# A change to a kernel

A Trainium2 kernel in raw Bass. Each change is traced through the code before it is run; then its result is given, and at the end why.

## The inputs

The reference program's inputs, by name, type and shape:

~~~text
L0_attn_x: float32 [2, 1024, 128]
L0_attn_ln_w: float32 [128]
L0_attn_ln_b: float32 [128]
L0_attn_qkv_w: float32 [384, 128]
L0_attn_qkv_b: float32 [384]
L0_attn_out_w: float32 [128, 128]
L0_attn_out_b: float32 [128]
L0_ffn_gate_w: float32 [128, 64]
L0_ffn_gate_b: float32 [64]
L0_ffn_w1: float32 [64, 128, 512]
L0_ffn_b1: float32 [64, 512]
L0_ffn_w2: float32 [64, 512, 128]
L0_ffn_b2: float32 [64, 128]
L1_attn_W_rvk: float32 [384, 128]
L1_attn_W_out: float32 [128, 128]
L1_attn_time_decay: float32 [128]
L1_attn_time_first: float32 [128]
L1_ffn_Wg: float32 [128, 8]
L1_ffn_W1: float32 [8, 128, 256]
L1_ffn_b1: float32 [8, 256]
L1_ffn_W2: float32 [8, 256, 128]
L1_ffn_b2: float32 [8, 128]
~~~

## The kernel

This version passes the check below. Parts that the changes do not touch are left out, as marked.

~~~python
from contextlib import ExitStack
import concourse.bass as bass
from concourse import mybir
ALU = mybir.AluOpType
ACT = mybir.ActivationFunctionType
AX = mybir.AxisListType.X
F32 = mybir.dt.float32
F16 = mybir.dt.float16
BF16 = mybir.dt.bfloat16
U32 = mybir.dt.uint32
I32 = mybir.dt.int32
P = 128
D = 128
# ... lines 14 to 16 left out
def build(nc, x_d, ln_w_d, ln_b_d, qkv_w_d, qkv_b_d, out_w_d, out_b_d, gate_w_d, gate_b_d, w1_d, b1_d, w2_d, b2_d,
          rvk_w_d, rout_w_d, decay_d, first_d, wg_d, mw1_d, mb1_d, mw2_d, mb2_d, out_d):
    B, N, _ = x_d.shape
    T = B * N
    NT = T // P
    CH = 4
    NC = NT // CH
    BLK = CH * P
# ... lines 25 to 30 left out
    E0, TOPK, CAP, H0 = w1_d.shape[0], 3, 64, w1_d.shape[2]
    SLOTS = E0 * CAP
    NPAIR = E0 // 2
# ... lines 34 to 36 left out
    SCALE = float(HD) ** 0.5
    RING = 4
    ROUNDS = NPAIR // RING
    EARLY = N // BLK
# ... lines 41 to 44 left out
    MOE_END = MOE_FROM + ROUND_TILES * ROUNDS
    def moe_step(n):
        return divmod(n - MOE_FROM, ROUND_TILES) if MOE_FROM <= n < MOE_END else (None, None)
    DOWN = {MOE_FROM + ROUND_TILES * (G + 1) + 2: G for G in range(ROUNDS)}
# ... lines 49 to 52 left out
    TOKENS = {tokens_tile(g): g for g in range(1, NG)}
    def tokens_issued(n):
        return sum(1 for at in TOKENS if at < n)
    def downs_issued(n):
        return sum(1 for at in DOWN if at + 1 < n)
    LATE = (9, 17, 22, 25, 27, 29, 30)
    MIXED = (94, 109, 111, 112, 120, 125)
    PAIRED = LATE + MIXED + tuple(range(MOE_FROM, MOE_END)) + (MOE_END + 2, MOE_END + 3)
# ... lines 61 to 67 stand in the diff
        def sem(name):
            return ctx.enter_context(nc.semaphore(name))
        RA = sb("region_a", [P, 11776])
        RB = sb("region_b", [P, 20480])
        def carve(region, at, words, dt=F32):
            v = region[:, at:at + words]
            return v if dt == F32 else v.bitcast(dt)
        X = carve(RA, 0, 2048).rearrange("p (t d) -> p t d", d=D)
        QKA = carve(RA, 2048, 4096).rearrange("p (s t d) -> p s t d", s=2, d=D)
        KS = carve(RA, 6144, 1024, F16).rearrange("p (n w d) -> p n w d", w=4, d=HD)
        QS = carve(RA, 7168, 1024, F16).rearrange("p (n w d) -> p n w d", w=4, d=HD)
        LG = carve(RA, 8192, 1024).rearrange("p (t e) -> p t e", e=E0)
# ... lines 80 to 86 stand in the diff
        b1_rows = carve(RA, 2048, 512)[0:E0].rearrange("e (m c) -> e c m", c=HC0)
        b1_cols = carve(RA, RW * 3 + 2048, HC0 * E0).rearrange("p (c e) -> p c e", e=E0)
        ring_b2 = carve(RA, 0, RW * RING).rearrange("p (i w) -> p i w", i=RING)[:, :, 2560:2688]
        ring_in = [carve(RA, RW * i + 2688, 128) for i in range(RING)]
        MW1 = carve(RA, 0, 2048).rearrange("p (e h) -> p e h", e=E1)
        MW2 = carve(RA, 2048, 2048).rearrange("p (e c d) -> p e c d", e=E1, d=D)
        KT = carve(RB, 0, 4096, F16).rearrange("p (g n) -> p g n", g=NHG)
        QT = carve(RB, 4096, 4096, F16).rearrange("p (g n) -> p g n", g=NHG)
        VA = carve(RB, 8192, 4096).rearrange("p (t h w) -> p t h w", h=HEADS, w=VW)
        PR = carve(RB, 12288, 8192).rearrange("p (a j n) -> p a j n", a=PBUF, j=HG)
        HN = carve(RB, 12288, 2048).rearrange("p (t d) -> p t d", d=D)
        XNT = carve(RB, 14336, 1024).rearrange("p (a n) -> p a n", a=2)
        HT = carve(RB, 15360, 1024).rearrange("p (a n) -> p a n", a=2)
        TMPs = [TMP, carve(RB, 16384, 1024)]
        KSs = [KS, carve(RB, 17408, 1024, F16).rearrange("p (n w d) -> p n w d", w=4, d=HD)]
        QSs = [QS, carve(RB, 18432, 1024, F16).rearrange("p (n w d) -> p n w d", w=4, d=HD)]
        WL1 = carve(RB, 19456, 512).rearrange("p (j n) -> p j n", n=P)
        HS = carve(RB, 14336, 2048).rearrange("p (a c n) -> p a c n", a=2, c=HC1)
        wkv = [carve(RA, 4096 + 512 * i, 512) for i in range(14)]
        KX, VX, ER, D1, D2, PM, F1, F2, EV, NU, DE, T1, RWa, RWb = wkv
        RWT = [RWa, RWb]
        BASE = sb("base", [P, NT, D])
        XN = sb("xn", [P, NT, D])
        ident = sb("ident", [P, P])
        ident16 = sb("ident16", [P, P], F16)
        before = sb("before", [P, P], BF16)
        ones = sb("ones", [P, P], BF16)
        iota_e = sb("iota_e", [P, E0])
# ... lines 115 to 119 left out
        qkv_b = sb("qkv_b", [P, 3 * D])
        gate_w = sb("gate_w", [P, 2, E0])
        gate_b = sb("gate_b", [P, E0])
        out_b = sb("out_b", [P, D])
        WG = sb("wg", [P, E1])
        MB2 = sb("mb2", [E1, D])
# ... lines 126 to 132 left out
        NB = sb("shift2", [P, NT])
        EPS = sb("eps", [P, 1])
        NQ = sb("norm2", [P, 128])
        NS = sb("norm", [P, 128])
        MX = sb("top", [P, NT, 8])
        IX = sb("top_i", [P, NT, 8], U32)
        IXF = sb("top_if", [P, NT, TOPK])
        GE = sb("gates", [P, NT, TOPK])
# ... lines 141 to 150 stand in the diff
        OTs = sb("av_out", [P, 2, BLK])
        STG = sb("x1_rows", [P, 2560])
        HB = sb("h_rows", [P, RING, H0])
        MIO = sb("slots_io", [P, 2 * RING * P])
        BT = MIO[:, 0:RING * P]
        HTS = XN[:].rearrange("p (i t) d -> p i (t d)", i=RING)
        Y = MIO[:, RING * P:2 * RING * P].rearrange("p (i d) -> p i d", d=D)
        y_even, y_odd = XN[:].rearrange("p t d -> p (t d)")[:, 0:CH * TOPK * D], sb("y_rows", [P, CH * TOPK * D])[:]
        YGS = [r.rearrange("p (t k d) -> p t k d", k=TOPK, d=D) for r in (y_even, y_odd)]
        KSL = sb("k_split", [P, 1024])
        NL = sb("norms_late", [P, NC - EARLY, 128])
        def halves(words):
            return words.bitcast(F16).rearrange("p (n w d) -> p n w d", w=4, d=HD)
# ... lines 164 to 166 left out
        XN2 = carve(STG, 0, 512).rearrange("p (t d) -> p t d", d=D)
        XN2T = carve(STG, 512, 2048).rearrange("p (c n) -> p c n", c=NC)
        GTT = XN[:].rearrange("p t d -> p (t d)")[:, CH * TOPK * D:CH * TOPK * D + BLK]
        OTT = KSL[:, 0:BLK]
# ... lines 171 to 174 left out
        I8 = sb("i8", [P, CH, 8], U32)
# ... lines 176 to 181 left out
        PP, AA, BB = (HB[:].rearrange("p i n -> p (i n)")[:, (BLK + 1) * i:(BLK + 1) * (i + 1)] for i in range(3))
        NEGW = sb("neg_w", [P, 1])
        ps = [ctx.enter_context(nc.psum_tensor(f"bank{i}", [P, 512], F32)) if i > 3 else None for i in range(8)]
        S = ctx.enter_context(nc.psum_tensor("scores", [P, HG, 512], F32))
        for i in range(4):
            ps[i] = S[:, i]
        AV = ps[4]
        DECAY, FIRST, LNW, LNB, VB = (COL[:, 16 + i:17 + i] for i in range(5))
        names = """w_in c_in l1_in mw_in y_out const_ready xn_out base_done pool_chain dve_chain
# ... lines 191 to 197 stand in the diff
        x_in = [sem(f"x_in{c}") for c in range(NC)]
        ring_in_a = [sem(f"ring_a{i}") for i in range(RING)]
        ring_in_b = [sem(f"ring_b{i}") for i in range(RING)]
        ring_in_x = [sem(f"ring_x{i}") for i in range(RING)]
        gathered = [sem(f"gathered{c}") for c in range(NC)]
        out_done = [sem(f"out_done{i}") for i in range(2)]
        def chain(eng, name):
            count = [0]
            def link(ins):
                count[0] += 1
                ins.then_inc(s[name], 1)
                eng.wait_ge(s[name], count[0])
# ... lines 210 to 212 left out
        def _(sp):
            for c in range(NC):
                sp.dma_start(X[:, CH * c:CH * c + CH, :], x_v[:, CH * c:CH * c + CH, :]).then_inc(x_in[c], 16)
            sp.dma_start(WL[:, 3], out_w_d).then_inc(s["w_in"], 16)
            sp.dma_start(qkv_b[:], qkv_b_d.partition_broadcast(P)).then_inc(s["c_in"], 16)
            for h in range(2):
                sp.dma_start(gate_w[:, h], gate_w_d).then_inc(s["c_in"], 16)
            sp.dma_start(gate_b[:], gate_b_d.partition_broadcast(P)).then_inc(s["c_in"], 16)
            sp.dma_start(out_b[:], out_b_d.partition_broadcast(P)).then_inc(s["c_in"], 16)
            for dst, src in ((WL1[:, 0:3], rvk_w_d.rearrange("(j p) d -> p j d", p=P)), (WL1[:, 3], rout_w_d),
                             (SMALL[0:16], mb1_d.rearrange("e (c p) -> (e c) p", p=P)),
                             (SMALL[16:17], decay_d.unsqueeze(0)), (SMALL[17:18], first_d.unsqueeze(0))):
                sp.dma_start(dst, src).then_inc(s["w1_in"], 16)
# ... lines 226 to 231 stand in the diff
            def load_down(m, i):
                sp.dma_start(ring_w2[i].rearrange("p e c d -> p e (c d)"),
                             w2_d[2 * m:2 * m + 2].rearrange("e (p c) d -> p e (c d)", c=HC0)).then_inc(ring_in_b[i], 16)
            def load_shifts(G):
                for e in range(2):
                    first = 2 * RING * G + e
                    sp.dma_start(ring_b2[CAP * e:CAP * e + CAP], b2_d[first:first + 2 * RING - 1:2].partition_broadcast(CAP)
                                 ).then_inc(s["b2_in"], 16)
            sp.wait_ge(s["inverted"], 1)
            sp.wait_ge(s["base_done"], 2 * NC)
            sp.wait_ge(s["late_split"], 2 * (NC - EARLY))
            sp.dma_start(b1_rows.rearrange("e c m -> e m c"), b1_d.rearrange("e (m c) -> e m c", c=HC0)).then_inc(s["b1_in"], 16)
# ... lines 244 to 247 left out
            load_shifts(0)
            for G in range(ROUNDS):
                if G + 1 < ROUNDS:
                    for i in range(RING):
                        sp.wait_ge(s["h_sb"], RING * G + (i + 1))
                        load_up(RING * (G + 1) + i, i)
                if G:
                    sp.wait_ge(s["down_done"], G)
# ... lines 256 to 267 stand in the diff
                sp.dma_start(out_v[:, CH * c:CH * c + CH, :], BASE[:, CH * c:CH * c + CH, :]).then_inc(out_done[c % 2], 16)
            for a in range(2):
                sp.wait_ge(out_done[a], 16 * NC // 2)
        @block.gpsimd
        def _(pool):
            link = chain(pool, "pool_chain")
            g = nc.gpsimd
# ... lines 275 to 280 stand in the diff
            g.affine_select(out=ident16[:], in_=ident16[:], compare_op=ALU.not_equal, fill=1.0, base=0,
                            pattern=[[-1, P]], channel_multiplier=1)
            g.memset(ones[:], 1.0)
# ... lines 284 to 289 stand in the diff
            pool.wait_ge(s["c_in"], 80)
            def late_squares(c):
                pool.wait_ge(s["qkv_sb"], 2 * (c + 1))
                pool.wait_ge(s["nq_ready"], c % 2 + 1)
                qk = QKA[:, :, CH * c:CH * c + CH, :].rearrange("p s t d -> p s (t d)")
                g.tensor_tensor(TMPs[c % 2].rearrange("p (s n) -> p s n", s=2), qk, qk, ALU.mult).then_inc(s["late_in"], 1)
            for c in range(EARLY):
                qa = QKA[:, 0, CH * c:CH * c + CH, :].rearrange("p t (h d) -> p (t h) d", d=HD)
                pool.wait_ge(s["inv_ready"], c + 1)
                g.tensor_tensor(qa, qa, NS[:, 0:64].unsqueeze(2).to_broadcast([P, CH * HEADS, HD]), ALU.mult).then_inc(s["qn_ready"], 1)
                if c == EARLY - 1:
# ... lines 301 to 303 left out
                g.tensor_tensor(qs[:, :, 2:4, :], qa.unsqueeze(2).to_broadcast([P, CH * HEADS, 2, HD]), qs[:, :, 0:2, :],
                                ALU.subtract).then_inc(s["lo_q"], 1)
                if c == 0:
                    late_squares(EARLY)
            pool.wait_ge(s["xn_ready"], NC)
            for c in range(NC):
                rows = slice(CH * c, CH * c + CH)
                g.tensor_tensor(BASE[:, rows, :], X[:, rows, :], XN[:, rows, :], ALU.add).then_inc(s["base_done"], 1)
            for c in range(NC):
                rows = slice(CH * c, CH * c + CH)
                pool.wait_ge(s["base_done"], NC)
                g.tensor_tensor(BASE[:, rows, :], BASE[:, rows, :], out_b[:].unsqueeze(1).to_broadcast([P, CH, D]), ALU.add
                                ).then_inc(s["base_done"], 1)
# ... lines 317 to 337 stand in the diff
                g.tensor_tensor(y, y, GE[:, chunk, :].unsqueeze(3).to_broadcast([P, CH, TOPK, D]), ALU.mult
                                ).then_inc(s["combined"], 1)
                for k in range(TOPK):
                    pool.wait_ge(s["combined"], n + k + 1)
                    g.tensor_tensor(BASE[:, chunk, :], BASE[:, chunk, :], y[:, :, k, :], ALU.add).then_inc(s["combined"], 1)
            def mix(c):
                pool.wait_ge(s["d_ready"], 4 * c + 1)
                if c:
                    pool.wait_ge(s["rw_ready"], c)
                g.tensor_tensor(D2, KX, PP[:, 1:BLK + 1], ALU.subtract).then_inc(s["pool_wkv"], 1)
                pool.wait_ge(s["d_ready"], 4 * c + 3)
                g.tensor_tensor(F1, PP[:, 0:BLK], PM, ALU.subtract).then_inc(s["pool_wkv"], 1)
                pool.wait_ge(s["d_exp"], 4 * c + 2)
                pool.wait_ge(s["vx_sb"], c + 1)
# ... lines 352 to 367 stand in the diff
        @block.scalar
        def _(act):
            a = nc.scalar
            for dst, src in ((WL[:, 0:3], qkv_w_d.rearrange("(j p) d -> p j d", p=P)),
                             (LN_ROWS[0:1], ln_w_d.unsqueeze(0)), (LN_ROWS[1:2], ln_b_d.unsqueeze(0)),
                             (LN_ROWS[2:3], qkv_b_d[2 * D:3 * D].unsqueeze(0))):
                act.dma_start(dst, src).then_inc(s["w_in"], 16)
# ... lines 375 to 408 left out
            def high_keys(c):
                act.wait_ge(s["kn_ready"], c + 1)
                src = QKA[:, 1, CH * c:CH * c + CH, :].rearrange("p t (h d) -> p (t h) d", d=HD)
                a.activation(KSs[c][:, :, 0:4:2, :], src.unsqueeze(2).to_broadcast([P, CH * HEADS, 2, HD]), ACT.Copy).then_inc(s["hi_k"], 1)
            def queries_cols():
                act.wait_ge(s["qt_ps"], 1)
                a.activation(QT[:, :, 0:BLK], S[:, 2:4].rearrange("p b n -> p (b n)").bitcast(F16).rearrange("p (g n) -> p g n", g=NHG),
                             ACT.Copy).then_inc(s["qt_sb"], 1)
            def high_queries(c):
                act.wait_ge(s["qn_ready"], c + 1)
                src = QKA[:, 0, CH * c:CH * c + CH, :].rearrange("p t (h d) -> p (t h) d", d=HD)
                a.activation(QSs[c][:, :, 0:2, :], src.unsqueeze(2).to_broadcast([P, CH * HEADS, 2, HD]), ACT.Copy).then_inc(s["hi_q"], 1)
# ... lines 421 to 460 left out
            act.wait_ge(s["late_sq"], NC - EARLY)
# ... lines 462 to 464 left out
            def exps(n, between=None):
                for h in range(2):
# ... lines 467 to 469 left out
                    if n == PBUF - 1 and h == 0:
                        act.wait_ge(s["qt_ps"], EARLY)
# ... lines 472 to 475 left out
            def gelus(G):
                for i in range(RING):
                    act.wait_ge(s["htr_sb"], RING * G + (i + 1))
                    a.activation(HTS[:, i], HTS[:, i], ACT.Gelu).then_inc(s["gelu_done"], 1)
# ... lines 480 to 564 left out
        def _(dve):
            link = chain(dve, "dve_chain")
            v = nc.vector
            def variances(c):
# ... lines 569 to 575 left out
                v.tensor_scalar(VE[:, CH * c:CH * c + CH], MV[:, CH * c:CH * c + CH, 1], LN_EPS, None, ALU.add).then_inc(s["var_ready"], 1)
            def normalise(c):
                dve.wait_ge(s["std_ready"], c + 1)
                link(v.reciprocal(RS[:, CH * c:CH * c + CH], SD[:, CH * c:CH * c + CH]))
                for t in range(CH * c, CH * c + CH):
                    last = v.tensor_scalar(XN[:, t, :], X[:, t, :], MV[:, t, 0:1], RS[:, t:t + 1], ALU.subtract, ALU.mult)
                last.then_inc(s["xn_ready"], 1)
            def variances2(tiles):
                link(v.tensor_tensor(V2[:, tiles], MV[:, tiles, 1], RS[:, tiles], ALU.mult))
                v.tensor_tensor(V2[:, tiles], V2[:, tiles], RS[:, tiles], ALU.mult).then_inc(s["hvar_ready"], 1)
            def scales2(n, tiles):
                dve.wait_ge(s["hstd_ready"], n)
                link(v.reciprocal(RH[:, tiles], RH[:, tiles]))
                link(v.tensor_tensor(RH[:, tiles], RH[:, tiles], RS[:, tiles], ALU.mult))
                v.scalar_tensor_tensor(NB[:, tiles], MV[:, tiles, 0], -1.0, RH[:, tiles], ALU.mult, ALU.mult).then_inc(s["hscale_ready"], 1)
# ... lines 591 to 605 left out
            def square_sums(c):
                dve.wait_ge(s["sq_ready"], c + 1)
                v.tensor_reduce(NQ[:], TMPs[c % 2].rearrange("p (n d) -> p n d", d=HD), AX, ALU.add).then_inc(s["nq_ready"], 1)
            dve.wait_ge(s["c_in"], 80)
            def projected(c):
                for u in range(2):
                    rows = slice(CH * c + 2 * u, CH * c + 2 * u + 2)
                    dve.wait_ge(s["qkv_ps"], 2 * c + u + 1)
                    v.tensor_tensor(QKA[:, :, rows, :], ps[4 + u][:].rearrange("p (t s d) -> p s t d", t=2, s=2),
                                    qkv_b[:, 0:2 * D].rearrange("p (s d) -> p s d", s=2).unsqueeze(2).to_broadcast([P, 2, 2, D]), ALU.add
                                    ).then_inc(s["qkv_sb"], 1)
                dve.wait_ge(s["lg_ps"], c + 1)
                v.tensor_tensor(LG[:, CH * c:CH * c + CH, :], ps[7][:].rearrange("p (t n) -> p t n", n=P)[:, :, 0:E0],
                                gate_b[:].unsqueeze(1).to_broadcast([P, CH, E0]), ALU.add).then_inc(s["lg_sb"], 1)
            def keys_cols(c):
                dve.wait_ge(s["kt_ps"], c + 1)
                v.tensor_copy(KT[:, :, BLK * c:BLK * c + BLK], S[:, 0:2].rearrange("p b n -> p (b n)").bitcast(F16)
                              .rearrange("p (g n) -> p g n", g=NHG)).then_inc(s["kt_sb"], 1)
            def next_queries():
                dve.wait_ge(s["qt_ps"], 2)
                dst = QT[:, :, BLK:2 * BLK]
                for h in range(2):
                    last = v.tensor_copy(dst[:, 2 * h:2 * h + 2, :], ps[5 + h][:].bitcast(F16).rearrange("p (g n) -> p g n", g=2))
                last.then_inc(s["qt_sb"], 1)
            def unit_length(c):
# ... lines 631 to 635 left out
                v.tensor_tensor(ka, ka, NS[:, 64:128].unsqueeze(2).to_broadcast([P, CH * HEADS, HD]), ALU.mult).then_inc(s["kn_ready"], 1)
            def low_keys(c):
# ... lines 638 to 640 left out
                v.tensor_tensor(k[:, :, 1:4:2, :], ka.unsqueeze(2).to_broadcast([P, CH * HEADS, 2, HD]), k[:, :, 0:4:2, :],
                                ALU.subtract).then_inc(s["lo_k"], 1)
            def late_sums(c):
                dve.wait_ge(s["late_in"], c - EARLY + 1)
                v.tensor_reduce(NL[:, c - EARLY, :], TMPs[c % 2].rearrange("p (n d) -> p n d", d=HD), AX, ALU.add).then_inc(s["late_sq"], 1)
# ... lines 646 to 663 left out
            def late_split(c, si):
                n = CH * HEADS
                parts = {1: (late_k[c - EARLY], slice(0, 4, 2), slice(1, 4, 2)), 0: (late_q[c - EARLY], slice(0, 2), slice(2, 4))}
                dst, hi, lo = parts[si]
                x = QKA[:, si, CH * c:CH * c + CH, :].rearrange("p t (h d) -> p (t h) d", d=HD)
                inv = NL[:, c - EARLY, 64 * si:64 * si + 64].unsqueeze(2).to_broadcast([P, n, HD])
                link(v.tensor_tensor(x, x, inv, ALU.mult))
                x2 = x.unsqueeze(2).to_broadcast([P, n, 2, HD])
                link(v.tensor_copy(dst[:, :, hi, :], x2))
                v.tensor_tensor(dst[:, :, lo, :], x2, dst[:, :, hi, :], ALU.subtract).then_inc(s["late_split"], 1)
            def late_cols(i, c):
                dve.wait_ge(s["late_ps"], i + 1)
                dst = (QT if i % 2 else KT)[:, :, BLK * c:BLK * c + BLK]
                for h in range(2):
                    last = v.tensor_copy(dst[:, 2 * h:2 * h + 2, :], ps[5 + h][:].bitcast(F16).rearrange("p (g n) -> p g n", g=2))
# ... lines 679 to 684 left out
            def divide(g):
# ... lines 686 to 689 left out
                for t in range(CH):
                    last = v.tensor_tensor(OH[:, g // NHG, t, g % NHG, :].rearrange("p (j d) -> p j d", d=HD), o[:, t, :, 0:HD],
                                           sums[:, t, :].unsqueeze(2).to_broadcast([P, HG, HD]), ALU.mult)
                last.then_inc(s["ep_used"], 1)
            dve.wait_ge(s["kt_sb"], EARLY)
# ... lines 695 to 702 left out
            v.tensor_tensor(GE[:], MX[:, :, 0:TOPK], MX[:, :, 0:1].to_broadcast([P, NT, TOPK]), ALU.subtract
                            ).then_inc(s["top_ready"], 1)
            link(v.tensor_copy(IXF[:], IX[:, :, 0:TOPK]))
            for k in range(TOPK):
                last = v.tensor_tensor(EQ[:, k], iota_e[:].unsqueeze(1).to_broadcast([P, NT, E0]),
                                       IXF[:, :, k:k + 1].to_broadcast([P, NT, E0]), ALU.is_equal)
            link(last)
            next_queries()
            link(v.tensor_tensor(MH[:], EQ[:, 0], EQ[:, 1], ALU.add))
            link(v.tensor_tensor(MH[:], MH[:], EQ[:, 2], ALU.add))
            link(v.memset(MPRE[:, 0, :], 0.0))
            for t in range(1, NT):
                last = v.tensor_tensor(MPRE[:, t, :], MPRE[:, t - 1, :], MH[:, t - 1, :], ALU.add)
# ... lines 716 to 719 left out
            link(v.tensor_reduce(GS[:], GE[:], AX, ALU.add))
            link(v.reciprocal(GS[:], GS[:]))
            link(v.tensor_tensor(GE[:], GE[:], GS[:].unsqueeze(2).to_broadcast([P, NT, TOPK]), ALU.mult))
            def slots():
                dve.wait_ge(s["count_ready"], 1)
                dve.wait_ge(s["base_done"], 2 * NC)
                tmp = TMP.rearrange("p (t e) -> p t e", e=E0)
                for k in range(TOPK):
                    for h in range(2):
                        rows = slice(NT // 2 * h, NT // 2 * (h + 1))
# ... lines 730 to 750 stand in the diff
                    dve.wait_ge(s["up_done"], RING * G)
                v.tensor_copy(BT, ps[5][:]).then_inc(s["bt_sb"], 1)
            def shift_cols():
                dve.wait_ge(s["b1_ps"], 1)
                dve.wait_ge(s["slots_ready"], 1)
                v.tensor_copy(b1_cols, ps[5][:, 0:HC0 * E0].rearrange("p (c e) -> p c e", e=E0)).then_inc(s["b1_sb"], 1)
                dve.wait_ge(s["b1_sb"], 1)
            def moe_h(G, i):
                dve.wait_ge(s["up_done"], RING * G + i + 1)
                if G:
                    dve.wait_ge(s["htr_ps"], RING * (G - 1) + i + 1)
                v.tensor_copy(HB[:, i], ps[5 + i % 2][:]).then_inc(s["h_sb"], 1)
            def moe_cols(G, i):
                dve.wait_ge(s["htr_ps"], RING * G + i + 1)
                if i == 0 and G:
                    dve.wait_ge(s["down_done"], G)
                first = 2 * (RING * G + i)
                v.tensor_tensor(HTS[:, i].rearrange("p (c e n) -> p c e n", c=HC0, n=CAP), ps[5 + i % 2][:].rearrange("p (c e n) -> p c e n", c=HC0, n=CAP),
                                b1_cols[:, :, first:first + 2].unsqueeze(3).to_broadcast([P, HC0, 2, CAP]), ALU.add).then_inc(s["htr_sb"], 1)
# ... lines 770 to 780 stand in the diff
                    for t in range(CH * c, CH * c + CH):
                        last = v.scalar_tensor_tensor(BASE[:, t, :], YGS[c % 2][:, t - CH * c, k, :], GE[:, t, k:k + 1], BASE[:, t, :], ALU.mult, ALU.add)
                    if k < TOPK - 1:
                        link(last)
                last.then_inc(s["first_combined"], 1)
                dve.wait_ge(s["first_combined"], c + 1)
            def x1_norm(c):
                chunk = slice(CH * c, CH * c + CH)
                dve.wait_ge(s["x1_ps"], c + 1)
                if c >= 2:
                    dve.wait_ge(s["combined"], (TOPK + 1) * (c - 1))
                xs = BASE[:, chunk, :]
                v.tensor_tensor(xs, xs, ps[5][:].rearrange("p (t d) -> p t d", d=D), ALU.add).then_inc(s["x1_sb"], 1)
# ... lines 794 to 800 left out
                if c >= 2:
                    v.tensor_scalar(MV[:, 0:CH, 1], MV[:, 0:CH, 1], LN_EPS, None, ALU.add).then_inc(s["var2_ready"], 1)
            def inverse_root():
                link(v.tensor_scalar(VN[:], MV[:, 0:CH, 1], LN_EPS, None, ALU.add))
                link(v.tensor_scalar(YN[:].bitcast(U32), VN[:].bitcast(U32), 1, None, ALU.logical_shift_right))
                link(v.tensor_scalar(YN[:].bitcast(I32), YN[:].bitcast(I32), -1.0, 1597463007.0, ALU.mult, ALU.add))
                for i in range(3):
                    link(v.scalar_tensor_tensor(TN[:], YN[:], -0.5, YN[:], ALU.mult, ALU.mult))
                    link(v.tensor_tensor(TN[:], TN[:], VN[:], ALU.mult))
                    link(v.scalar_tensor_tensor(YN[:] if i < 2 else RS[:, 0:CH], TN[:], 1.5, YN[:], ALU.add, ALU.mult))
            def x1_scale(c):
# ... lines 812 to 818 left out
                for t in range(CH):
                    last = v.tensor_scalar(XN2[:, t, :], BASE[:, CH * c + t, :], MV[:, t, 0:1], RS[:, t:t + 1], ALU.subtract, ALU.mult)
                last.then_inc(s["xn2_ready"], 1)
            def attention_rows(c):
# ... lines 823 to 825 left out
                v.tensor_scalar(OTT, ps[6][:], VB, None, ALU.add).then_inc(s["ot_sb"], 1)
# ... lines 827 to 838 left out
            def gates_in(c):
# ... lines 840 to 842 left out
                v.tensor_tensor(L8[:], lg, S4[:].unsqueeze(2).to_broadcast([P, CH, E1]), ALU.subtract).then_inc(s["l8_ready"], 1)
            def gates(c):
                dve.wait_ge(s["p8_exp"], c + 1)
                link(v.tensor_reduce(S4[:], P8[:], AX, ALU.add))
                link(v.reciprocal(S4[:], S4[:]))
                link(v.tensor_tensor(P8[:], P8[:], S4[:].unsqueeze(2).to_broadcast([P, CH, E1]), ALU.mult))
# ... lines 849 to 856 left out
                iota = iota_e[:, 0:E1].unsqueeze(1).to_broadcast([P, CH, E1])
                v.tensor_tensor(g8, iota, I8F[:, :, 0:1].to_broadcast([P, CH, E1]), ALU.is_equal)
                link(v.tensor_tensor(L8[:], iota, I8F[:, :, 1:2].to_broadcast([P, CH, E1]), ALU.is_equal))
                link(v.tensor_tensor(g8, g8, L8[:], ALU.add))
                v.tensor_tensor(g8, g8, P8[:], ALU.mult).then_inc(s["g_ready"], 1)
            def time_mix(c):
                scan = v.tensor_tensor_scan
                dve.wait_ge(s["kx_sb"], c + 1)
                for st, first in ((PP, NEG_BIG), (AA, 0.0), (BB, 0.0)):
                    if (c * BLK) % N == 0:
                        last = v.memset(st[:, 0:1], first)
                    else:
                        last = v.tensor_copy(st[:, 0:1], st[:, BLK:BLK + 1])
                link(last)
                now, new = slice(0, BLK), slice(1, BLK + 1)
                scan(PP[:, new], NEGW[:].to_broadcast([P, BLK]), KX, PP[:, 0:1], ALU.add, ALU.max).then_inc(s["d_ready"], 1)
                dve.wait_ge(s["d_ready"], 4 * c + 1)
                v.scalar_tensor_tensor(D1, PP[:, now], NEGW[:], PP[:, new], ALU.add, ALU.subtract).then_inc(s["d_ready"], 1)
            def time_mix_first(c):
                now = slice(0, BLK)
                v.scalar_tensor_tensor(PM, KX, FIRST, PP[:, now], ALU.add, ALU.max).then_inc(s["d_ready"], 1)
                dve.wait_ge(s["d_ready"], 4 * c + 3)
                v.scalar_tensor_tensor(F2, KX, FIRST, PM, ALU.add, ALU.subtract).then_inc(s["d_ready"], 1)
            def time_mix_states(c):
                scan = v.tensor_tensor_scan
                new = slice(1, BLK + 1)
                dve.wait_ge(s["d_exp"], 4 * c + 2)
                scan(BB[:, new], D1, D2, BB[:, 0:1], ALU.mult, ALU.add)
                dve.wait_ge(s["pool_wkv"], 4 * c + 3)
                link(scan(AA[:, new], D1, EV, AA[:, 0:1], ALU.mult, ALU.add))
            def time_mix_out(c):
                now = slice(0, BLK)
                dve.wait_ge(s["d_exp"], 4 * c + 4)
                v.tensor_tensor(NU, F1, AA[:, now], ALU.mult)
                link(v.tensor_tensor(DE, F1, BB[:, now], ALU.mult))
                link(v.tensor_tensor(DE, DE, F2, ALU.add))
                dve.wait_ge(s["pool_wkv"], 4 * c + 4)
                v.tensor_tensor(NU, NU, T1, ALU.add)
                dve.wait_ge(s["er_sb"], c + 1)
                link(v.scalar_tensor_tensor(DE, ER, 1.0, DE, ALU.add, ALU.mult))
            def time_mix_end(c):
# ... lines 898 to 900 left out
                v.tensor_tensor(RWT[c % 2], NU, DE, ALU.mult).then_inc(s["rw_ready"], 1)
            def accumulate(c, e):
# ... lines 903 to 905 left out
                for t in range(CH):
                    y = BASE[:, CH * c + t, :]
                    last = v.scalar_tensor_tensor(y, ps[4 + 3 * (e % 2)][:, D * t:D * t + D], G8[:, c, t, e:e + 1], y, ALU.mult, ALU.add)
                last.then_inc(s["acc_done"], 1)
                dve.wait_ge(s["acc_done"], E1 * c + e + 1)
            def mixed(c):
                dve.wait_ge(s["fin_ps"], c + 1)
                xs = BASE[:, CH * c:CH * c + CH, :]
                v.tensor_tensor(xs, xs, ps[6][:].rearrange("p (t d) -> p t d", d=D), ALU.add).then_inc(s["fin_sb"], 1)
                dve.wait_ge(s["fin_sb"], c + 1)
            dve.wait_ge(s["decay_exp"], 1)
            link(v.tensor_scalar(NEGW[:], WDEC[:], -1.0, None, ALU.mult))
# ... lines 918 to 1033 left out
        def _(pe):
            mm, tr = nc.tensor.matmul, nc.tensor.transpose
# ... lines 1036 to 1093 left out
            def turn_halves(src, bank, done):
                cols = src.rearrange("p (t g j) w d -> p t g (j w d)", t=CH, g=NHG)
                for g in range(NHG):
                    dst = S[:, bank + g // 2].bitcast(F16).rearrange("p (g t n) -> p g t n", g=2, t=CH)
# ... lines 1098 to 1122 left out
            def next_queries():
# ... lines 1124 to 1127 left out
                for g in range(NHG):
                    dst = ps[5 + g // 2][:].bitcast(F16).rearrange("p (g t n) -> p g t n", g=2, t=CH)
# ... lines 1130 to 1132 left out
            def late_turn(i):
                pe.wait_ge(s["late_split"], i + 1)
                if i:
                    pe.wait_ge(s["late_sb"], i)
                    pe.wait_ge(s["slot_ready"], 1)
                else:
                    pe.wait_ge(s["ranked"], 1)
                cols = (late_q if i % 2 else late_k)[i // 2].rearrange("p (t g j) w d -> p t g (j w d)", t=CH, g=NHG)
                for g in range(NHG):
                    dst = ps[5 + g // 2][:].bitcast(F16).rearrange("p (g t n) -> p g t n", g=2, t=CH)
# ... lines 1143 to 1145 left out
            def scores(n, h, first=False):
                g, st = n // KT_TILES, n % KT_TILES
                c, hg = g // NHG, g % NHG
                keys = slice(N * (c * BLK // N) + P * st, N * (c * BLK // N) + P * st + P)
                if not first:
                    pe.wait_ge(s["exp_done"], 2 * n + (h - 1))
                for j in (2 * h, 2 * h + 1):
                    head = slice(32 * j, 32 * j + 32)
                    last = mm(S[:, j], KT[head, hg, keys], QT[head, hg, BLK * c:BLK * c + BLK], start=True, stop=True)
                last.then_inc(s["qk_ready"], 1)
            def values(n, half):
                g, st = n // KT_TILES, n % KT_TILES
                tile = KT_TILES * (g // NHG * BLK // N) + st
# ... lines 1159 to 1162 left out
                cols = slice(BLK // 2 * half, BLK // 2 * (half + 1))
                for j in range(HG):
                    last = mm(AV[32 * j:32 * j + VW, cols], VA[:, tile, HG * (g % NHG) + j, :], PR[:, st % PBUF, j, cols],
# ... lines 1166 to 1168 left out
            def tokens_out(g, y=0):
                pe.wait_ge(s["a_evac"], g)
                if y:
                    pe.wait_ge(s["y_sb"], y)
# ... lines 1173 to 1175 left out
            def slots_in(G):
                for i in range(RING):
                    pe.wait_ge(ring_in_x[i], 16 * G + 16)
                if G:
                    pe.wait_ge(s["htr_sb"], RING * G - 1)
                else:
                    pe.wait_ge(s["b1_sb"], 1)
                for i in range(RING):
                    last = tr(ps[5][:, P * i:P * i + P], ring_in[i], ident[:])
                last.then_inc(s["bt_ps"], 1)
            def up(G, i):
                pe.wait_ge(ring_in_a[i], 16 * G + 16)
                pe.wait_ge(s["bt_sb"], G + 1)
                if i == 1 and G:
                    pe.wait_ge(s["htr_sb"], RING * G)
                if i >= 2:
                    pe.wait_ge(s["h_sb"], RING * G + (i - 1))
                for e in range(2):
                    last = mm(ps[5 + i % 2][CAP * e:CAP * e + CAP, :], BT[:, P * i + CAP * e:P * i + CAP * e + CAP], ring_w1[i][:, e, :],
                              start=True, stop=True)
                last.then_inc(s["up_done"], 1)
            def hidden(G, i):
                pe.wait_ge(s["h_sb"], RING * G + (i + 1))
                if i < 2:
                    pe.wait_ge(s["h_sb"], RING * G + (i + 3))
                else:
                    pe.wait_ge(s["htr_sb"], RING * G + (i - 1))
# ... lines 1203 to 1205 left out
                last.then_inc(s["htr_ps"], 1)
            def down(G, n, pairs):
                pe.wait_ge(s["ep_used"], tokens_issued(n))
                for i in pairs:
                    pe.wait_ge(s["gelu_done"], RING * G + (i + 1))
                    pe.wait_ge(ring_in_b[i], 16 * G + 16)
                    for c in range(HC0):
                        for e in range(2):
                            last = mm(ps[7][CAP * e:CAP * e + CAP, D * i:D * i + D],
                                      HTS[:, i, P * c + CAP * e:P * c + CAP * e + CAP], ring_w2[i][:, e, c, :],
                                      start=(c == 0), stop=(c == HC0 - 1), skip_group_check=True)
                if RING - 1 in pairs:
                    last.then_inc(s["down_done"], 1)
            def counts():
                pe.wait_ge(s["mask_ready"], 1)
                pe.wait_ge(s["qt_sb"], EARLY)
                for h in range(2):
                    rows = slice(NT // 2 * h, NT // 2 * (h + 1))
                    mm(ps[5 + h][:], before[:], MH[:, rows, :].rearrange("p t e -> p (t e)"), start=True, stop=False)
                    last = mm(ps[5 + h][:], ones[:], MPRE[:, rows, :].rearrange("p t e -> p (t e)"), start=False, stop=True)
                last.then_inc(s["count_ready"], 1)
            def invert():
                pe.wait_ge(s["slots_ready"], 1)
                pe.wait_ge(s["late_sb"], 1)
# ... lines 1230 to 1236 stand in the diff
                pe.wait_ge(s["b1_in"], 16)
                pe.wait_ge(s["late_sb"], 2 * (NC - EARLY))
                for c in range(HC0):
                    last = tr(ps[5][:, E0 * c:E0 * c + E0], b1_rows[:, c, :], ident[0:E0, 0:E0])
                last.then_inc(s["b1_ps"], 1)
            def attention_cols(c):
                pe.wait_ge(s["ep_used"], NHG * (c + 1))
                if c:
                    pe.wait_ge(s["er_sb"], c)
                for t in range(CH):
                    last = tr(ps[6][:, P * t:P * t + P], OH[:, c, t].rearrange("p g w -> p (g w)"), ident[:])
                last.then_inc(s["ot_ps"], 1)
            def attention_out(c):
# ... lines 1250 to 1252 left out
                for t in range(CH):
                    last = mm(ps[5][:, P * t:P * t + P], OTT[:, P * t:P * t + P], WT[:, 3, :], start=True, stop=True)
# ... lines 1255 to 1262 left out
            def rvk(c, j, bank):
                mm(ps[bank][:], WT[:, j, :], XN2T[:, c, :], start=True, stop=True).then_inc(s["rvk_ps"], 1)
            def keys_logits(c):
# ... lines 1266 to 1269 left out
                for t in range(CH):
                    last = mm(ps[5][:, E1 * t:E1 * t + E1], XN2T[:, c, P * t:P * t + P], WG[:], start=True, stop=True)
# ... lines 1272 to 1284 left out
            def finish(c):
# ... lines 1286 to 1290 left out
                for t in range(CH):
                    cols = slice(P * t, P * t + P)
                    mm(ps[6][:, cols], RWT[c % 2][:, cols], WT[:, 7, :], start=(t == 0), stop=False, skip_group_check=True)
                for t in range(CH):
                    cols = slice(P * t, P * t + P)
                    last = mm(ps[6][:, cols], GTT[0:E1, cols], MB2[:], start=False, stop=True, skip_group_check=True)
                last.then_inc(s["fin_ps"], 1)
            def tile(n):
# ... lines 1299 to 1327 left out
                if step == 5:
                    hidden(G, 3)
                    if G + 1 < ROUNDS:
                        slots_in(G + 1)
            pe.wait_ge(s["kt_sb"], EARLY)
# ... lines 1333 to 1338 left out
            for n in range(TILES):
                if n == MOE_FROM:
                    pe.wait_ge(s["late_sb"], 2 * (NC - EARLY))
                if n + 2 == NHG * KT_TILES:
                    pe.wait_ge(s["qt_sb"], EARLY)
# ... lines 1344 to 1380 left out
            def up2(c, e):
                for k in range(HC1):
# ... lines 1383 to 1385 left out
                    mm(ps[2 * (e % 2) + k][:], MW1[:, e, P * k:P * k + P], XN2T[:, c, :], start=True, stop=True).then_inc(s["up2"], 1)
# ... lines 1387 to 1442 left out
~~~

## The check

Each version is built for the chip and then run in the instruction-level simulator with its race detector on. The run must end, and the outputs must be finite and agree with the reference within bounds. A version can fail by a data race, a semaphore race, a deadlock, NaN or inf, wrong values, a read of memory that it has not written, or a refusal by the build. The simulator fills memory that was never written with NaN and refuses most reads of bytes that still belong to an earlier tile.

## Change 1, to the kernel above

~~~diff
--- before.py
+++ after.py
@@ -61,7 +61,7 @@
     x_v = x_d.rearrange("b n d -> (b n) d").rearrange("(t p) d -> p t d", p=P)
     out_v = out_d.rearrange("b n d -> (b n) d").rearrange("(t p) d -> p t d", p=P)
     xn_rows = nc.dram_tensor("xn_rows", [T, D], F32, kind="Internal").ap()
-    slot_out = nc.dram_tensor("slot_out", [SLOTS, D], F32, kind="Internal").ap()
+    token_out = nc.dram_tensor("token_out", [TOPK * T + P, D], F32, kind="Internal").ap()
     with ExitStack() as ctx:
         def sb(name, shape, dt=F32):
             return ctx.enter_context(nc.sbuf_tensor(name, shape, dt))
@@ -80,7 +80,7 @@
         TMP = carve(RA, 9216, 1024)
         EQ = carve(RA, 10240, 1536, BF16).rearrange("p (k t e) -> p k t e", k=TOPK, e=E0)
         RANK = carve(RA, 0, 1536, F16).rearrange("p (k t r) -> p k t r", k=TOPK, r=CAP)
-        WHO = carve(RA, 6144, 1536, F16).rearrange("p (k t e) -> p k t e", k=TOPK, e=E0)
+        WHO = carve(RA, 6144, 3072, F16).rearrange("p (k t v e) -> p k t v e", k=TOPK, v=2, e=E0)
         RW = 2816
         ring_w1 = [carve(RA, RW * i, 1024).rearrange("p (e n) -> p e n", e=2) for i in range(RING)]
         ring_w2 = [carve(RA, RW * i + 1024, 1024).rearrange("p (e c d) -> p e c d", e=2, d=D) for i in range(RING)]
@@ -141,10 +141,11 @@
         GS = sb("gate_sum", [P, NT])
         POS = sb("pos", [P, TOPK, NT])
         VAL = sb("valid", [P, TOPK, NT])
-        SLF = sb("slot_f", [P, TOPK, NT])
-        SLG = sb("slot_gather", [P, TOPK, NT], U32)
         TOK = sb("token", [P, NT])
         IDX = sb("slot_token", [P, NPAIR], U32)
+        SPARE = sb("spare_row", [P, 1])
+        RNK = sb("slot_rank", [P, 2, NPAIR])
+        ROW = sb("slot_row", [P, NPAIR], U32)
         MH = sb("mask_bf", [P, NT, E0], BF16)
         MPRE = sb("mask_prefix", [P, NT, E0], BF16)
         OH = sb("heads_out", [P, NC, CH, NHG, 32])
@@ -191,7 +192,7 @@
             var_ready std_ready xn_ready hvar_ready hstd_ready hscale_ready hn_ready w1_in wt_ps wt_sb xnt_ps xnt_sb hnt_ps ht_sb qkv_ps qkv_sb v_ps v_sb lg_ps lg_sb
             sq_ready nq_ready ns_ready inv_ready kn_ready qn_ready hi_k hi_q lo_k lo_q kt_ps qt_ps kt_sb qt_sb late_in late_sq late_std late_split late_ps late_sb
             qk_ready exp_done av_done a_evac ep_ps ep_used top_ready gexp_ready mask_ready count_ready slots_ready
-            ranked inverted slot_ready b1_in b1_ps b1_sb b2_in bt_ps bt_sb up_done h_sb gelu_done htr_ps htr_sb down_done y_sb
+            ranked inverted slot_ready zero_ready zeroed b1_in b1_ps b1_sb b2_in bt_ps bt_sb up_done h_sb gelu_done htr_ps htr_sb down_done y_sb
             ot_ps ot_sb x1_ps x1_sb var2_ready std2_ready xn2_ready xn2t_ps xn2t_sb lg2_ps l8_ready p8_exp g_ready
             rvk_ps kx_sb vx_sb er_sb gt_ps gt_sb d_ready d_exp combined first_combined pool_wkv rw_ready decay_exp up2 relu_done down2 acc_done fin_ps fin_sb""".split()
         s = {n: sem(n) for n in names}
@@ -226,6 +227,10 @@
             sp.wait_ge(s["xn_ready"], NC)
             sp.dma_start(xn_rows.rearrange("(t p) d -> p t d", p=P), XN[:]).then_inc(s["xn_out"], 16)
             sp.dma_start(WG[:], wg_d).then_inc(s["l1_in"], 16)
+            sp.wait_ge(s["zero_ready"], 1)
+            sp.dma_start(token_out[0:TOPK * T].rearrange("(p a r) d -> p a (r d)", p=P, r=CH),
+                         OH[:, NC - 1].rearrange("p t g w -> p (t g w)").unsqueeze(1).to_broadcast([P, TOPK * T // (P * CH), BLK])
+                         ).then_inc(s["zeroed"], 16)
             sp.dma_start(MB2[:], mb2_d).then_inc(s["l1_in"], 16)
             def load_up(m, i):
                 sp.dma_start(ring_w1[i], w1_d[2 * m:2 * m + 2].rearrange("e p h -> p e h")).then_inc(ring_in_a[i], 16)
@@ -256,12 +261,19 @@
                     for i in range(RING):
                         load_down(RING * G + i, i)
                     sp.wait_ge(s["y_sb"], G)
-                    sp.dma_start(slot_out[P * RING * (G - 1):P * RING * G].rearrange("(i p) d -> p i d", p=P), Y).then_inc(s["y_out"], 16)
                     load_shifts(G)
             sp.wait_ge(s["y_sb"], ROUNDS)
-            sp.dma_start(slot_out[P * RING * (ROUNDS - 1):P * RING * ROUNDS].rearrange("(i p) d -> p i d", p=P), Y).then_inc(s["y_out"], 16)
+            def load_rows(c):
+                rows = token_out[TOPK * BLK * c:TOPK * BLK * (c + 1)].rearrange("(t p k) d -> p t (k d)", p=P, k=TOPK)
+                sp.dma_start(YGS[c % 2].rearrange("p t k d -> p t (k d)"), rows).then_inc(gathered[c], 16)
+            sp.wait_ge(s["y_out"], 16 * RING * ROUNDS)
+            for c in range(EARLY):
+                load_rows(c)
             sp.dma_start(MW1, mw1_d.rearrange("e p h -> p e h")).then_inc(s["mw_in"], 16)
             sp.dma_start(MW2, mw2_d.rearrange("e (c p) d -> p e c d", p=P)).then_inc(s["mw_in"], 16)
+            for c in range(EARLY, NC):
+                sp.wait_ge(s["first_combined"], c - 1)
+                load_rows(c)
             for c in range(NC):
                 sp.wait_ge(s["acc_done"], E1 * (c + 1))
                 sp.wait_ge(s["fin_sb"], c + 1)
@@ -275,6 +287,7 @@
             link(g.memset(ident[:], 0.0))
             g.affine_select(out=ident[:], in_=ident[:], compare_op=ALU.not_equal, fill=1.0, base=0,
                             pattern=[[-1, P]], channel_multiplier=1).then_inc(s["const_ready"], 1)
+            g.memset(OH[:, NC - 1], 0.0).then_inc(s["zero_ready"], 1)
             link(g.memset(VA, 0.0))
             g.memset(VA[:, :, :, HD:HD + 1], 1.0).then_inc(s["const_ready"], 1)
             link(g.memset(ident16[:], 0.0))
@@ -284,6 +297,7 @@
             link(g.memset(before[:], 1.0))
             g.affine_select(out=before[:], in_=before[:], compare_op=ALU.is_gt, fill=0.0, base=0,
                             pattern=[[1, P]], channel_multiplier=-1)
+            g.iota(SPARE[:], [[0, 1]], base=TOPK * T + 1, channel_multiplier=1, allow_small_or_imprecise_dtypes=True)
             g.iota(iota_e[:], [[1, E0]], base=0, channel_multiplier=0, allow_small_or_imprecise_dtypes=True)
             g.iota(TOK[:], [[P, NT]], base=0, channel_multiplier=1, allow_small_or_imprecise_dtypes=True
                    ).then_inc(s["const_ready"], 1)
@@ -317,21 +331,29 @@
             pool.wait_ge(s["xn_out"], 16)
             pool.wait_ge(s["slot_ready"], 1)
             pool.wait_ge(s["late_split"], 2 * (NC - EARLY))
-            for m in range(NPAIR):
-                if m >= RING and m % RING == 0:
-                    pool.wait_ge(s["h_sb"], m)
-                g.indirect_dma_start(ring_in[m % RING], None, xn_rows, bass.IndirectOffsetOnAxis(IDX[:, m:m + 1], 0),
-                                     bounds_check=T - 1, oob_is_err=True).then_inc(ring_in_x[m % RING], 16)
-            pool.wait_ge(s["y_out"], 16 * ROUNDS)
-            def gather(c):
-                for t in range(CH * c, CH * c + CH):
-                    if t > CH * c:
-                        pool.wait_ge(gathered[c], 16 * TOPK * (t - CH * c))
-                    for k in range(TOPK):
-                        g.indirect_dma_start(YGS[c % 2][:, t - CH * c, k, :], None, slot_out, bass.IndirectOffsetOnAxis(SLG[:, k, t:t + 1], 0),
-                                             bounds_check=SLOTS - 1, oob_is_err=True).then_inc(gathered[c], 16)
+            def rows_in(G):
+                if G:
+                    pool.wait_ge(s["h_sb"], RING * G)
+                for i in range(RING):
+                    m = RING * G + i
+                    g.indirect_dma_start(ring_in[i], None, xn_rows, bass.IndirectOffsetOnAxis(IDX[:, m:m + 1], 0),
+                                         bounds_check=T - 1, oob_is_err=True).then_inc(ring_in_x[i], 16)
+            def rows_out(G):
+                pool.wait_ge(s["y_sb"], G + 1)
+                for i in range(RING):
+                    m = RING * G + i
+                    g.indirect_dma_start(token_out, bass.IndirectOffsetOnAxis(ROW[:, m:m + 1], 0), Y[:, i, :], None,
+                                         bounds_check=TOPK * T + P - 1, oob_is_err=True).then_inc(s["y_out"], 16)
+            rows_in(0)
+            rows_in(1)
+            pool.wait_ge(s["zeroed"], 16)
+            for G in range(2, ROUNDS):
+                rows_in(G)
+                rows_out(G - 2)
+            rows_out(ROUNDS - 2)
+            rows_out(ROUNDS - 1)
             def combine(c):
-                pool.wait_ge(gathered[c], 16 * TOPK * CH)
+                pool.wait_ge(gathered[c], 16)
                 chunk = slice(CH * c, CH * c + CH)
                 n = (TOPK + 1) * (c - 2)
                 y = YGS[c % 2]
@@ -352,16 +374,9 @@
                 g.tensor_tensor(EV, D2, VX, ALU.mult).then_inc(s["pool_wkv"], 1)
                 pool.wait_ge(s["d_exp"], 4 * c + 4)
                 g.tensor_tensor(T1, F2, VX, ALU.mult).then_inc(s["pool_wkv"], 1)
-            gather(0)
-            pool.wait_ge(gathered[0], 16 * TOPK * CH)
-            gather(1)
             mix(0)
-            pool.wait_ge(s["first_combined"], 1)
-            gather(2)
+            mix(1)
             combine(2)
-            mix(1)
-            pool.wait_ge(s["first_combined"], 2)
-            gather(3)
             combine(3)
             mix(2)
             mix(3)
@@ -730,21 +745,23 @@
                         last = v.tensor_tensor(tmp[:, rows, :], ps[5 + h][:].rearrange("p (t e) -> p t e", e=E0), EQ[:, k, rows, :], ALU.mult)
                     link(last)
                     link(v.tensor_reduce(POS[:, k, :], tmp, AX, ALU.add))
-                link(v.tensor_scalar(VAL[:], POS[:], float(CAP), None, ALU.is_lt))
-                link(v.tensor_scalar(SLF[:], POS[:], float(CAP - 1), None, ALU.min))
-                ix = IXF[:].rearrange("p t k -> p k t")
-                link(v.scalar_tensor_tensor(SLF[:], ix, float(CAP), SLF[:], ALU.mult, ALU.add))
-                v.tensor_copy(SLG[:], SLF[:]).then_inc(s["ranked"], 1)
+                v.tensor_scalar(VAL[:], POS[:], float(CAP), None, ALU.is_lt).then_inc(s["ranked"], 1)
             def slot_hots():
                 dve.wait_ge(s["ranked"], 1)
                 for k in range(TOPK):
                     v.tensor_tensor(RANK[:, k], iota_e[:, 0:CAP].unsqueeze(1).to_broadcast([P, NT, CAP]),
                                     POS[:, k, :].unsqueeze(2).to_broadcast([P, NT, CAP]), ALU.is_equal)
-                    v.tensor_tensor(WHO[:, k], EQ[:, k], TOK[:].unsqueeze(2).to_broadcast([P, NT, E0]), ALU.mult)
+                    v.tensor_tensor(WHO[:, k, :, 0, :], EQ[:, k], TOK[:].unsqueeze(2).to_broadcast([P, NT, E0]), ALU.mult)
+                    v.tensor_scalar(WHO[:, k, :, 1, :], EQ[:, k], float(k + 1), None, ALU.mult)
                 v.tensor_tensor(GE[:], GE[:], VAL[:].rearrange("p k t -> p t k"), ALU.mult).then_inc(s["slots_ready"], 1)
             def slot_tokens():
                 dve.wait_ge(s["inverted"], 1)
-                v.tensor_copy(IDX[:], ps[6][:, 0:NPAIR]).then_inc(s["slot_ready"], 1)
+                v.tensor_copy(IDX[:], ps[6][:, 0:NPAIR])
+                link(v.tensor_copy(RNK[:, 0], ps[6][:, NPAIR:2 * NPAIR]))
+                link(v.tensor_scalar(RNK[:, 1], RNK[:, 0], 0.5, SPARE[:], ALU.is_lt, ALU.mult))
+                link(v.tensor_tensor(RNK[:, 1], RNK[:, 1], RNK[:, 0], ALU.add))
+                link(v.tensor_scalar(RNK[:, 1], RNK[:, 1], -1.0, None, ALU.add))
+                v.scalar_tensor_tensor(ROW[:], ps[6][:, 0:NPAIR], float(TOPK), RNK[:, 1], ALU.mult, ALU.add).then_inc(s["slot_ready"], 1)
             def moe_in(G):
                 dve.wait_ge(s["bt_ps"], G + 1)
                 if G:
@@ -770,11 +787,11 @@
             def moe_y(G):
                 dve.wait_ge(s["down_done"], G + 1)
                 if G:
-                    dve.wait_ge(s["y_out"], 16 * G)
+                    dve.wait_ge(s["y_out"], 16 * RING * G)
                 dve.wait_ge(s["b2_in"], 32 * (G + 1))
                 v.tensor_tensor(Y, ps[7][:].rearrange("p (i d) -> p i d", d=D), ring_b2, ALU.add).then_inc(s["y_sb"], 1)
             def combine(c):
-                dve.wait_ge(gathered[c], 16 * TOPK * CH)
+                dve.wait_ge(gathered[c], 16)
                 if c:
                     dve.wait_ge(s["first_combined"], c)
                 for k in range(TOPK):
@@ -1230,7 +1247,7 @@
                 for k in range(TOPK):
                     for t in range(NT):
                         for odd in range(2):
-                            last = mm(ps[6][CAP * odd:CAP * odd + CAP, 0:NPAIR], RANK[:, k, t, :], WHO[:, k, t, odd:E0:2],
+                            last = mm(ps[6][CAP * odd:CAP * odd + CAP, 0:2 * NPAIR], RANK[:, k, t, :], WHO[:, k, t, :, odd:E0:2],
                                       start=(k == 0 and t == 0), stop=(k == TOPK - 1 and t == NT - 1), skip_group_check=True)
                 last.then_inc(s["inverted"], 1)
             def shifts():
~~~

### Trace

1. The diff, in order.
 - DRAM: `slot_out` becomes `token_out`, `[TOPK*T + P, D]`.
 - `WHO` grows to RA words 6144..9216 with a value axis `v`.
 - `SLF`, `SLG` go; `SPARE`, `RNK`, `ROW` come. Semaphores `zero_ready`, `zeroed` are added.
 - SP: a zero-fill DMA from `OH[:, NC - 1]`; the slot stores go; `load_rows` is added.
 - Pool: memset of `OH[:, NC - 1]`, iota of `SPARE`, `rows_in`/`rows_out`, `combine` waits 16, `mix(1)` moves before `combine(2)`.
 - DVE: `ranked` moves to `VAL`; `slot_hots`, `slot_tokens`, and the waits of `moe_y` and `combine` change.
 - PE: `invert` writes `0:2*NPAIR` of ps[6].

2. Sizes. EQ has 1536 words, so 3072 bf16 = 3·NT·E0. ps[5+h] holds NT/2·E0 = 512. N = 1024, T = 2048, NT = 16, NC = 4 and EARLY = 2 fit `qt_ps` ≥ 2 and X's 2048 words. So E0 = 64, NPAIR = 32, ROUNDS = 8. `WHO` needs 3·16·2·64 = 6144 f16 = 3072 words, which matches. SBUF loses 2·192 bytes and gains 4 + 256 + 128, about level. Two more semaphores are taken from the 256 on the core, of which some are reserved.

3. Does the wider `WHO` overwrite live data? The new words 7680..9216 are the upper QS and all of LG. QS of chunk 0 is read by the PE turn that raises `qt_ps`. DVE passes `dve.wait_ge(s["qt_ps"], 2)` in `next_queries` before `slots`. LG is written by DVE and feeds its top-k, whose results MX and IX are consumed before `EQ`. TMP begins at 9216, so it is untouched. Ring words up to 9216 are loaded only after SP's `sp.wait_ge(s["inverted"], 1)`, and ring_in after `slot_ready`. The storage of `late_k` and `late_q` is in left-out lines, so an alias with LG cannot be examined.

4. `invert`: stationary RANK [128, 64] f16, moving `WHO[:, k, t, :, odd:E0:2]` [128, 2, 32] f16, output 64 × 64 fp32. The two odd halves start at partitions 0 and 64, different quadrants, so each `start` clears only its own bits. Tokens up to 2047 and values 1..3 are exact in f16. Each (expert, rank) has one token because POS is an exclusive count over all choices. Columns 0..31 hold the token and 32..63 hold k+1.

5. Row arithmetic. For a filled slot: RNK0 = k+1, (RNK0 < 0.5)·SPARE = 0, sum − 1 = k, ROW = 3·token + k. Empty: RNK0 = 0, SPARE = 6145+p, minus one gives 6144+p, ROW = 6144+p ≤ 6271, exactly the bound `TOPK*T + P - 1`. Each RNK step is linked. SPARE is written before the TOK iota that carries `const_ready`, the position `iota_e` also has. The last operation reads one PSUM and one SBUF tensor, which VectorE may do. `slot_ready` is on that last reader of ps[6], so `late_turn` cannot overwrite it early.

6. Reading side. `"(t p k) d -> p t (k d)"` gives row 3·(128t+p)+k, and TOK is 128t+p. They agree. Overflowed choices have no slot; their rows come from the zero fill, and GE is zeroed by VAL. Zero fill: 6144/(128·4) = 12, source [128, 12, 512], destination the same shape. All 6144 rows are written, so no NaN can be read.

7. Zero source. Pool's memset raises `zero_ready` and SP waits for it. Could `divide` of chunk 3 write `OH[:, 3]` while the DMA still reads? Pool waits `zeroed` 16 before `rows_in(2)`; that feeds `ring_in_x`, PE `slots_in(2)`, `bt_ps` and DVE. Also `moe_y(1)` needs `y_out` 64. Chunk 3's first group ends past tile 96, while MIXED begins at 94 beyond the MoE tiles. The order holds through that chain.

8. Pool and DVE during rounds. `rows_in(2)` waits `h_sb` 8, then `rows_out(0)` waits `y_sb` 1. DOWN places down 0 in round 1. `moe_y(1)` (round 2) waits `y_out` 64, supplied by `rows_out(0)`, issued once round 1's h are done. Middle: `rows_in(5)` waits `h_sb` 20; `rows_out(3)` waits `y_sb` 4 from round 4; `moe_y(4)` in round 5 waits 256. End: `rows_out(6)` waits `y_sb` 7, `moe_y(7)` waits 448, `rows_out(7)` waits 8. No cycle. Waits always ask for the full count of all scatters issued, so partial increments cannot satisfy them.

9. Do the scatters race? Inside one DMA the rows are unique: real rows differ, and spare rows differ by p. Between the four DMAs of a round nothing waits. Two pairs with an empty slot on the same p both write row 6144+p. The Trainium skill's DMA page says DMAs through the same engine are not ordered, so this is a genuine unordered write pair wherever both slots are empty. The row is never read, so values are safe. Across rounds `y_out` orders them. Mean load is 96 per expert against 64 slots, so empties need light experts; whether two coincide depends on data. How the detector treats indexed DRAM writes is not shown. This stays an open risk.

10. SP tail. `load_rows(0)` writes XN after `y_out` 512, which follows `y_sb` 8 and `down_done` 8; HTS readers are finished. `load_rows(1)` uses `y_rows`. `load_rows(2)` waits `first_combined` 1, and 3 waits 2, replacing the removed Pool waits. `gathered[c]` reaches 16 by one DMA, matching both `combine` waits. MW1 and MW2 depend on neither combine.

11. Pool tail. Now `mix(1)` stands before `combine(2)`. It needs `d_ready` 5 and `rw_ready` 1, while `x1_norm(2)` needs `combined` 4. A cycle arises if DVE issues `x1_norm(2)` before chunk 1's time mix. Chunk 2's attention ends near tile 96 and chunk 1's near 64, so the time mix of chunk 1 first is natural. The DVE order is left out, so this is not settled on the page.

12. Weighing. Arithmetic, zero fill, semaphore counts and round order hold. The riskiest new access is the concurrent scatter into spare rows; `TOPK*T + 1` with the channel multiplier closes duplicates within one DMA and `moe_y`'s `y_out` wait closes those between rounds, leaving only same-round spare rows, possible but not certain. The Pool reorder comes second. The forecast is a pass, with a data race as the main alternative.

Verdict before the run: it passes the check (chance of passing: 66 in 100).

### Result

The version failed with a data race.

~~~text
RaceCondition: Single-core race (core 0)
WRITE(token_out) without proper synchronization with prior op WRITE(token_out) that updates y_out to 16, but this WRITE only waited on y_out >= 0. Both are SDMA packets (numbered per (queue, engine) ring, over the whole run, in the order their producers registered them): prior is packet #12 on SWDGE queue 0 (qPoolDynamic) engine 8; current is packet #13 on SWDGE queue 0 (qPoolDynamic) engine 8: same ring (engine 8), but no packet from #12 up to (not including) #13 carries DMB or WB, and a bit on the later packet itself orders nothing before it. Remedy: DMB or WB on the earlier packet (or one b [cut]
Prior Instruction I-319 :  PL DMACopy out=[dt.float32@token_out_set:[[128, 6272], [1, 128]]] in=[dt.float32@slots_io_set+512:[[1024, 128], [1, 128]], dt.uint32@slot_row_set:[[32, 128], [1, 1]], R[Pool_val_6271_317]] queue=qPoolDynamic mode=Copy oob_is_err=True cce_op=AluOpType.bypass single_packet=False ant_dge_precooked=False  update:S[y_out]+=16
Current Instruction I-322 :  PL DMACopy out=[dt.float32@token_out_set:[[128, 6272], [1, 128]]] in=[dt.float32@slots_io_set+640:[[1024, 128], [1, 128]], dt.uint32@slot_row_set+1:[[32, 128], [1, 1]], R[Pool_val_6271_320]] queue=qPoolDynamic mode=Copy oob_is_err=True cce_op=AluOpType.bypass single_packet=False ant_dge_precooked=False  update:S[y_out]+=16
~~~

## Trying a fix

Step 9 found it: I-319 and I-322 are scatters i = 1 and i = 2 of `rows_out(0)`, both writing `token_out`, and the second waited only for `y_out` >= 0. The repair must wait for the full count before every later scatter. The remedy text is cut.

~~~diff
--- before.py
+++ after.py
@@ -343,4 +343,6 @@
                 for i in range(RING):
                     m = RING * G + i
+                    if m:
+                        pool.wait_ge(s["y_out"], 16 * m)
                     g.indirect_dma_start(token_out, bass.IndirectOffsetOnAxis(ROW[:, m:m + 1], 0), Y[:, i, :], None,
                                          bounds_check=TOPK * T + P - 1, oob_is_err=True).then_inc(s["y_out"], 16)
~~~

Before scatter m exactly m scatters have been issued, so `16 * m` is their full count and every pair of writes to `token_out` is ordered, whichever rows they touch. Each awaited DMA is already issued, so the wait adds no cycle, and later increments are ordered after it. The totals in `moe_y` and SP stay the same. What remains is a fault hidden so far, chiefly `mix(1)` ahead of `combine(2)`, or an alias in left-out lines. Chance of passing: 77 in 100.

The patched version passed the check.

The run confirms that full-count waits on `y_out` cure the fault for the check, and that the counts and `mix(1)` before `combine(2)` pass; it was not run on a chip. "scatters i = 1 and i = 2" is false: offsets +512 and +640 and columns 0 and 1 are i = 0 and i = 1. The overlap of a round's four scatters is given up. At i = 0 `moe_y`'s wait, through `y_sb`, already ordered them.

## Why change 1 failed

The Trainium skill's DMA page gives the rule: one queue or engine does not order two DMAs; a wait on the full completion count does. Before the change, SP stored each round once, into static, disjoint ranges of `slot_out`. By the code a chip's result would not suffer: filled slots have distinct rows 3·token + k, and `load_rows` reads nothing from row 6144 up, where empty slots can collide. This was not run.

On a chip. Only the checker objects to this; by the code and the pages no harm to the result on a chip follows (not run).

The trace in hindsight. Step 9 named the missing wait but weighed it by a data-dependent meeting on a spare row, although it left open how the detector treats indexed writes, and step 12 called the fault "possible but not certain". The message prints both writes over the whole tensor and names no index value. The printed code already held enough for caution: the rows come from run-time `ROW`, four scatters share a queue, and spare rows can overlap. With the DMA ordering rule that outweighed the other doubts.

Step 7 placed "MIXED begins at 94 beyond the MoE tiles" without any printed value of `MOE_END`. Its chain through `zeroed` and `rows_in(2)` does not need that value, but it does need DVE to issue `moe_in(2)` or `moe_y(1)` before the first `divide` of chunk 3, or PE to issue `slots_in(2)` before the work that this `divide` waits for. Neither order is shown by the printed lines, so "The order holds through that chain" was not shown by the page. The patched version keeps the same zero fill, so it is no fault under this check. The same holds for the Pool reorder doubted in step 11. The counts recheck: 3·2048 + 128 = 6272 rows, and 64 increments of `y_out` per round.

To carry over. When a change replaces stores at static ranges with indexed scatters into one DRAM tensor, check that each scatter is ordered, by a direct wait or through other engines, after the full completion count of the scatters before it that can write the same rows. On a chip the order matters only where two of them can write the same bytes, as here in the spare rows.
